# A change to a kernel

A Trainium2 kernel in raw Bass. Each change is traced through the code before it is run; then its result is given, and at the end why.

## The inputs

From the reference program:

~~~python
kernel_name = 'mk_cond_resid_d2_seqx_r4_a6ac93'
_drawn_inputs = setup_inputs
def setup_inputs(seed: int=0):
    np.random.seed(seed)
    _w = jnp.asarray
    def _rec_inputs():
        import jax
        import jax.numpy as jnp
        _rk = jax.random.key(seed)
        x = -0.000125 + 0.9999 * jax.random.normal(jax.random.fold_in(_rk, 1), (2, 1024, 256), jnp.float32)
        _lenS = 1024 - jax.random.randint(jax.random.fold_in(_rk, 7), (2,), 0, max(1, 1024 // 4) + 1, jnp.int32)
        _lenS2 = 1024 - jax.random.randint(jax.random.fold_in(_rk, 8), (2,), 0, max(1, 1024 // 4) + 1, jnp.int32)
        cond_1024 = 0.00513981 + 1.0024 * jax.random.normal(jax.random.fold_in(_rk, 11), (2, 256), jnp.float32)
        return (x, cond_1024)
    x, cond_1024 = _rec_inputs()
    def _L0_cond_setup():
        import jax, jax.numpy as jnp
        import numpy as np
        IN_FEATURES = 256
        OUT_FEATURES = 256
        BATCH = 32
        SEQ = 256
        EPS = 1e-08
        key = jax.random.key(seed)
        k1, k2, k3 = jax.random.split(key, 3)
        Efou = jax.random.normal(k1, (BATCH, SEQ, IN_FEATURES), dtype=jnp.float32)
        y = jax.random.normal(k2, (BATCH, IN_FEATURES), dtype=jnp.float32)
        weight = jax.random.normal(k3, (IN_FEATURES, OUT_FEATURES), dtype=jnp.float32)
        return {'Efou': Efou, 'y': y, 'weight': weight}
    _L0_cond_all = _L0_cond_setup()
    _L0_cond_in = {k: v for k, v in _L0_cond_all.items() if k in ('weight',)}
    del _L0_cond_all
    def _L1_cond_setup():
        import jax, jax.numpy as jnp
        import numpy as np
        import math
        N, T, D, H = (64, 128, 256, 256)
        key = jax.random.key(seed)
        k1, k2, k3, k4 = jax.random.split(key, 4)
        x = jax.random.normal(k1, (N, T, D), dtype=jnp.float32)
        h0 = jax.random.normal(k2, (N, H), dtype=jnp.float32)
        Wx = jax.random.normal(k3, (D, 4 * H), dtype=jnp.float32) / math.sqrt(D)
        Wh = jax.random.normal(k4, (H, 4 * H), dtype=jnp.float32) / math.sqrt(H)
        b = jnp.zeros((4 * H,), dtype=jnp.float32)
        return {'x': x, 'h0': h0, 'Wx': Wx, 'Wh': Wh, 'b': b}
    _L1_cond_all = _L1_cond_setup()
    _L1_cond_in = {k: v for k, v in _L1_cond_all.items() if k in ('Wx', 'Wh', 'b')}
    del _L1_cond_all
    return {'x': x, 'cond_1024': cond_1024, 'L0_cond_weight': _L0_cond_in['weight'], 'L1_cond_Wx': _L1_cond_in['Wx'], 'L1_cond_Wh': _L1_cond_in['Wh'], 'L1_cond_b': _L1_cond_in['b']}
def setup_inputs(seed=0):
    import zlib
    import numpy as np
    out = dict(_drawn_inputs(seed))
    spreads = {'L1_cond_b': (0.0, 0.355)}
    factors = {}
    for name, (base, spread) in spreads.items():
        noise = np.random.default_rng([zlib.crc32(name.encode()), seed]).standard_normal(out[name].shape)
        drawn = base * np.exp(spread * noise) if base else spread * noise
        out[name] = jnp.asarray(drawn.astype(out[name].dtype))
    for name, factor in factors.items():
        out[name] = (out[name] * factor).astype(out[name].dtype)
    return out
~~~

## The kernel

This version passes the check below. Parts that the changes do not touch are left out, as marked.

~~~python
from contextlib import ExitStack
import concourse.bass as bass
from concourse import mybir
F32 = mybir.dt.float32
F16 = mybir.dt.float16
BF16 = mybir.dt.bfloat16
U32 = mybir.dt.uint32
ALU = mybir.AluOpType
ACT = mybir.ActivationFunctionType
AX = mybir.AxisListType
P = 128
BANK = 512
# ... lines 13 to 18 stand in the diff
EXPONENT = 0x7F800000
GATE_I, GATE_F, GATE_O, GATE_G = range(4)
I_BANK, G_SUM, F_BANK, O_BANK, G_BANK, FO_SUM, CELL, O_REST = range(8)
BANK_OF_GATE = (I_BANK, F_BANK, O_BANK, G_BANK)
def cond_resid_lstm(nc, x, cond, w, wx, wh, bias, out):
    B, T, D = x.shape
    K = D // P
    M = wx.shape[1] // P
# ... lines 27 to 36 stand in the diff
        def sem(name):
            return ctx.enter_context(nc.semaphore(name))
        x_rows = sb("x_rows", [P, B * NT, D])
        w_sb = sb("w_sb", [P, K, D])
        wx_sb = sb("wx_sb", [P, K, G * D])
        wh_sb = sb("wh_sb", [P, K, G * D])
        small_rows = sb("small_rows", [NSMALL, P])
        ident = sb("ident", [P, P])
        ident_b = sb("ident_b", [P, P], BF16)
        ones_row = sb("ones_row", [1, P])
        small = sb("small", [P, NSMALL])
        ys = sb("ys", [P, B, K])
        ys2 = sb("ys2", [P, B, K])
        w2 = sb("w2", [P, K, D])
        wy = sb("wy", [P, B, K, D])
        var = sb("var", [P, CB])
        root = sb("root", [P, CB])
        d0 = sb("d0", [P, CB])
        d_tmp = sb("d_tmp", [P, 3, CB])
        d_sb = sb("d_sb", [P, CB])
        wmax = sb("wmax", [P, 1])
        wmax1 = sb("wmax1", [1, 2])
        scales_row = sb("scales_row", [1, 2])
        scales = sb("scales", [P, 2])
        w_scale = sb("w_scale", [P, 1])
        bias_s = sb("bias_s", [P, M])
        h0wh = sb("h0wh", [P, M, B])
        xt = sb("xt", [P, K, B, T])
        xw = sb("xw", [P, M, B, T])
        wh_s = sb("wh_s", [P, K, G * D])
        wh_p = sb("wh_p", [P, 2, K, G * D], F16)
        ring = sb("ring", [P, UNROLL, G, 3, CB], BF16)
        rest = sb("rest", [P, M * B, HALF])
        hring = sb("hring", [P, UNROLL, CB])
        sig_f = sb("sig_f", [P, CB])
        scan_in = sb("scan_in", [P, 6 * CB + 2 + 2])
        scan_a = scan_in[:, 0:3 * CB].rearrange("p (c s) -> p c s", s=3)
        scan_b = scan_in[:, 3 * CB + 2:6 * CB + 2].rearrange("p (c s) -> p c s", s=3)
        sig_ig = scan_in[:, 2:6 * CB + 2].rearrange("p (h c s) -> p h c s", h=2, s=3)[:, :, :, 0]
        scan_h = sb("scan_h", [P, CB, 3])
        h_parts = sb("h_parts", [P, 2, CB, 3], F16)
        y_tile = sb("y_tile", [P, K * B, P])
        y_rows = sb("y_rows", [P, B, D])
        psum = ctx.enter_context(nc.psum_tensor("psum", [P, 8, BANK], F32))
        banks = [psum[:, i, :] for i in range(8)]
        pre_f = banks[FO_SUM][:, 0:CB]
        pre_o = banks[FO_SUM][:, CB:CB + B]
# ... lines 84 to 89 stand in the diff
        s_zero, s_ident, s_identb, s_ones = sem("s_zero"), sem("s_ident"), sem("s_identb"), sem("s_ones")
        s_filled = sem("s_filled")
        s_act, s_dve = sem("s_act"), sem("s_dve")
        s_ys2, s_w2, s_wy = sem("s_ys2"), sem("s_w2"), sem("s_wy")
        s_wh2, s_wx2 = sem("s_wh2"), sem("s_wx2")
        s_wmax, s_scales = sem("s_wmax"), sem("s_scales")
        s_chain = sem("s_chain")
        s_bias, s_var, s_whs = sem("s_bias"), sem("s_var"), sem("s_whs")
        s_wh_hi, s_wh_lo, s_start = sem("s_wh_hi"), sem("s_wh_lo"), sem("s_start")
        s_table = sem("s_table")
        s_pool = sem("s_pool")
        ring_full, ring_used = sem("ring_full"), sem("ring_used")
        hring_saved, pool_seen = sem("hring_saved"), sem("pool_seen")
        h_hi, h_lo, h_all = sem("h_hi"), sem("h_lo"), sem("h_all")
        f_mm, g_mm = sem("f_mm"), sem("g_mm")
        o0_mm, o_mm = sem("o0_mm"), sem("o_mm")
        f_sum, o0_sum = sem("f_sum"), sem("o0_sum")
# ... lines 107 to 123 stand in the diff
        def read_out(g):
            who = groups[g][1]
            return (s_act if who == "act" else s_dve), sum(1 for _, e in groups[:g + 1] if e == who)
        def last_read(kind, n=None):
            found = {}
            for g, (what, who) in enumerate(groups):
                if what[0] == kind and (n is None or what[3] == n):
                    found[who] = read_out(g)
            return list(found.values())
        block = ctx.enter_context(nc.Block())
        @block.sync
        def _(sp):
            sp.dma_start(small_rows[0:B * K, :], cond.rearrange("b (k p) -> (b k) p", p=P)).then_inc(s_small, 16)
            sp.dma_start(small_rows[B * K:NSMALL, :], bias.rearrange("(m p) -> m p", p=P)).then_inc(s_small, 16)
            sp.dma_start(wh_sb[:, :, :], wh.rearrange("(k p) o -> p k o", p=P)).then_inc(s_wh, 16)
            tiles = BANK // P
            for n in range(NB):
                for b in range(B):
                    sp.dma_start(x_rows[:, b * NT + n * tiles:b * NT + (n + 1) * tiles, :],
                                 x[b, n * BANK:(n + 1) * BANK].rearrange("(n p) d -> p n d", p=P)).then_inc(s_x[b][n], 16)
            sp.dma_start(wx_sb[:, :, :], wx.rearrange("(k p) o -> p k o", p=P)).then_inc(s_wx, 16)
            def store(n):
                sp.dma_start(out[:, n * P:(n + 1) * P, :].rearrange("b t d -> t b d"), y_rows[:, :, :]).then_inc(s_out, 16)
            for n in range(NT - 1):
                sp.wait_ge(y_read, B * K * (n + 1))
                store(n)
            for b in range(B):
                sp.wait_ge(y_act, b + 1)
                sp.wait_ge(y_dve, b + 1)
                sp.dma_start(out[b, (NT - 1) * P:T, :], y_rows[:, b, :]).then_inc(s_out, 16)
            sp.wait_ge(s_out, 16 * (1 + NT - 1 + B))
        @block.gpsimd
        def _(pool):
# ... lines 157 to 162 left out
            nc.gpsimd.tensor_copy(ident_b[:, :], ident[:, :]).then_inc(s_identb, 1)
            xw_t = xw[:, :, :, :].rearrange("p m b t -> p (m b) t")
            xt_t = xt[:, :, :, :].rearrange("p k b t -> p (k b) t")
            def parts(half, part):
                return ring[:, half * HALF:(half + 1) * HALF, :, part, :].rearrange("p s g c -> p g c s")
            def by_gate(ap):
                return ap.rearrange("p (g c) s -> p g c s", g=G)
            def settle():
                pool.wait_ge(s_pool, 1)
                pool.sem_inc(s_pool, -1)
            def split(half, t0):
                src = by_gate(xw_t[:, :, bass.ds(t0, HALF)])
                res = by_gate(rest[:, :, :])
                nc.gpsimd.tensor_copy(parts(half, 0), src).then_inc(s_pool, 1)
                settle()
                nc.gpsimd.tensor_tensor(res, src, parts(half, 0), ALU.subtract).then_inc(s_pool, 1)
                settle()
                nc.gpsimd.tensor_copy(parts(half, 1), res).then_inc(s_pool, 1)
                settle()
                nc.gpsimd.tensor_tensor(parts(half, 2), res, parts(half, 1), ALU.subtract).then_inc(ring_full, 1)
            def save(half, t0):
                now = xt_t[:, :, bass.ds(t0, HALF)]
                nc.gpsimd.tensor_tensor(now, now, hring[:, half * HALF:(half + 1) * HALF, :].rearrange("p s c -> p c s"),
                                        ALU.add).then_inc(hring_saved, 1)
            nc.gpsimd.memset(rest[:, 0, 0:1], 0.0).then_inc(hring_saved, 2)
            pool.wait_ge(s_wx, 16)
            nc.gpsimd.tensor_scalar(wx_sb[:, :, GATE_G * D:G * D], wx_sb[:, :, GATE_G * D:G * D], 2.0, None, ALU.mult).then_inc(s_wx2, 1)
# ... lines 190 to 202 stand in the diff
                    pool.wait_ge(ring_used, 1)
                    pool.sem_inc(ring_used, -1)
                    split(half, t + UNROLL + half * HALF)
                    pool.wait_ge(h_all, t + (half + 1) * HALF)
# ... lines 207 to 221 stand in the diff
                save(half, T - UNROLL + half * HALF)
        @block.tensor
        def _(pe):
            def start_group(what):
                g = order[what]
                if g >= 8:
                    pe.wait_ge(*read_out(g - 8))
                return banks[g % 8]
            def mm(out_, lhs, rhs, first, last):
                return nc.tensor.matmul(out_, lhs, rhs, start=first, stop=last, skip_group_check=True)
            pe.wait_ge(s_ident, 1)
            pe.wait_ge(s_small, 32)
            nc.tensor.transpose(start_group(("small",))[:, 0:NSMALL], small_rows[:, :],
                                ident[0:NSMALL, 0:NSMALL]).then_inc(s_filled, 1)
            bank = start_group(("var",))
            pe.wait_ge(s_ys2, 1)
            pe.wait_ge(s_w2, 1)
            for m in range(K):
                for k in range(K):
                    last = mm(bank[:, m * B:(m + 1) * B], w2[:, k, m * P:(m + 1) * P], ys2[:, :, k], m == 0 and k == 0, k == K - 1)
            last.then_inc(s_filled, 1)
            def transpose_x(n):
                for b in range(B):
                    pe.wait_ge(s_x[b][n], 16)
                    for k in range(K):
                        bank = start_group(("xt", b, k, n))
                        for j in range(BANK // P):
# ... lines 249 to 263 stand in the diff
            h0 = small[:, 0:B * K].rearrange("p (b k) -> p b k", k=K)
            for m in range(M):
                for k in range(K):
                    last = mm(bank[:, m * B:(m + 1) * B], wh_sb[:, k, m * P:(m + 1) * P], h0[:, :, k], m == 0 and k == 0, k == K - 1)
            last.then_inc(s_filled, 1)
            bank = start_group(("wmax",))
            pe.wait_ge(s_wmax, 1)
            nc.tensor.transpose(bank[0:1, 0:P], wmax[:, :], ident[:, :]).then_inc(s_filled, 1)
            transpose_x(0)
            bank = start_group(("scales",))
            pe.wait_ge(s_scales, 2)
            pe.wait_ge(s_ones, 1)
            mm(bank[:, 0:2], ones_row[:, :], scales_row[:, :], True, True).then_inc(s_filled, 1)
# ... lines 277 to 296 stand in the diff
            pe.wait_ge(s_identb, 1)
            def apart(gate, first, last):
                return banks[BANK_OF_GATE[gate]][:, 2 * B * first:2 * B * last].rearrange("p (c q b) -> p c q b", q=2, b=B)
            def together(bank, first, last):
                return banks[bank][:, B * first:B * last].rearrange("p (c b) -> p c b", b=B)
            def in_ring(gate, u, part, first, last):
                return ring[:, u, gate, part, B * first:B * last].rearrange("p (c b) -> p c b", b=B)
            def input_apart(gate, u, first, last):
                columns = apart(gate, first, last)
                mm(columns.rearrange("p c q b -> p q c b"), ident_b[:, :],
                   ring[:, u, gate, 0:2, B * first:B * last].rearrange("p q (c b) -> p q c b", b=B), True, True)
                return mm(columns[:, :, 0, :], ident_b[:, :], in_ring(gate, u, 2, first, last), False, True)
            def input_together(gate, bank, u, first, last):
                for part in range(3):
                    mm_ = mm(together(bank, first, last), ident_b[:, :], in_ring(gate, u, part, first, last), part == 0, True)
                return mm_
            def products(gate, bank, h_part, first, last):
                for c in range(first, last):
                    m = gate * K + c
                    for k in range(K):
                        for w_part in range(2):
                            mm_ = mm(together(bank, c, c + 1)[:, 0, :], wh_p[:, w_part, k, m * P:(m + 1) * P],
                                     h_parts[:, h_part, k * B:(k + 1) * B, 2], False, True)
                return mm_
            def products_apart(gate, first, last):
                for c in range(first, last):
                    m = gate * K + c
                    for k in range(K):
                        for w_part in range(2):
                            mm_ = mm(apart(gate, c, c + 1)[:, 0, :, :], wh_p[:, w_part, k, m * P:(m + 1) * P],
                                     h_parts[:, :, k * B:(k + 1) * B, 2], False, True)
# ... lines 328 to 337 stand in the diff
                    input_apart(GATE_F, u, 0, K)
                    input_apart(GATE_G, u, 0, K)
                    input_together(GATE_I, I_BANK, u, 0, K)
                    pe.wait_ge(o_act, t + u + 1)
                    input_apart(GATE_O, u, 0, 1)
                    last = input_together(GATE_O, O_REST, u, 1, K)
                    if u % HALF == HALF - 1:
                        last.then_inc(ring_used, 1)
                    pe.wait_ge(h_hi, t + u + 1)
# ... lines 347 to 371 stand in the diff
                    last = nc.tensor.transpose(banks[B * b + k][:, 0:P], xt[:, k, b, T - P:T], ident[:, :])
                last.then_inc(y_filled, 1)
        @block.vector
        def _(dve):
            chain = [0]
            def link(ins):
                chain[0] += 1
                ins.then_inc(s_chain, 1)
                dve.wait_ge(s_chain, chain[0])
            def group(what):
                dve.wait_ge(s_filled, order[what] + 1)
                return bank_of(what)
            dve.wait_ge(*read_out(order[("small",)]))
            link(nc.vector.tensor_scalar(ys[:, :, :], small[:, 0:B * K].rearrange("p (b k) -> p b k", k=K),
                                         1.0 / float(D) ** 0.5, None, ALU.mult))
            nc.vector.tensor_tensor(ys2[:, :, :], ys[:, :, :], ys[:, :, :], ALU.mult).then_inc(s_ys2, 1)
            dve.wait_ge(s_w, 16)
            nc.vector.tensor_tensor(w2[:, :, :], w_sb[:, :, :], w_sb[:, :, :], ALU.mult).then_inc(s_w2, 1)
            dve.wait_ge(s_wh, 16)
            nc.vector.tensor_scalar(wh_sb[:, :, GATE_G * D:G * D], wh_sb[:, :, GATE_G * D:G * D], 2.0, None, ALU.mult).then_inc(s_wh2, 1)
            nc.vector.tensor_scalar(small[:, B * K + GATE_G * K:NSMALL], small[:, B * K + GATE_G * K:NSMALL],
                                    2.0, None, ALU.mult).then_inc(s_wh2, 1)
            dve.wait_ge(s_wh2, 2)
            nc.vector.tensor_reduce(wmax[:, :], wh_sb[:, :, :], AX.XY, ALU.max, apply_absolute_value=True).then_inc(s_wmax, 1)
            for b in range(B):
                for k in range(K):
                    nc.vector.tensor_scalar(wy[:, b, k, :], w_sb[:, k, :], ys[:, b, k:k + 1], None, ALU.mult).then_inc(s_wy, 1)
            bank = group(("var",))
            nc.vector.tensor_scalar(var[:, :], bank[:, 0:CB], EPS, None, ALU.add).then_inc(s_dve, 1)
            def read_x(n):
# ... lines 402 to 416 stand in the diff
            link(nc.vector.reciprocal(d0[:, :], root[:, :]))
            link(nc.vector.tensor_tensor(d_tmp[:, 0, :], d0[:, :], d0[:, :], ALU.mult))
            link(nc.vector.tensor_tensor(d_tmp[:, 1, :], d_tmp[:, 0, :], var[:, :], ALU.mult))
            link(nc.vector.tensor_scalar(d_tmp[:, 2, :], d_tmp[:, 1, :], -0.5, 1.5, ALU.mult, ALU.add))
            link(nc.vector.tensor_tensor(d_sb[:, :], d_tmp[:, 2, :], d0[:, :], ALU.mult))
            bank = group(("wmax",))
            nc.vector.tensor_reduce(wmax1[:, 0:1], bank[0:1, 0:P], AX.X, ALU.max).then_inc(s_dve, 1)
            dve.wait_ge(*read_out(order[("wmax",)]))
            link(nc.vector.tensor_scalar(wmax1[:, 0:1], wmax1[:, 0:1], 4.0, None, ALU.max))
            link(nc.vector.tensor_scalar(wmax1[:, 0:1].bitcast(U32), wmax1[:, 0:1].bitcast(U32), EXPONENT, None, ALU.bitwise_and))
            link(nc.vector.tensor_scalar(wmax1[:, 1:2].bitcast(U32), wmax1[:, 0:1].bitcast(U32), EXPONENT, None, ALU.bitwise_xor))
            nc.vector.tensor_scalar(scales_row[:, 0:1], wmax1[:, 1:2], 2.0 ** (W_TOP - 1 + H_SCALE), None, ALU.mult).then_inc(s_scales, 1)
            nc.vector.tensor_scalar(scales_row[:, 1:2], wmax1[:, 0:1], 2.0 ** -(W_TOP + H_SCALE), None, ALU.mult).then_inc(s_scales, 1)
            read_x(0)
            bank = group(("scales",))
            nc.vector.tensor_copy(scales[:, :], bank[:, 0:2]).then_inc(s_dve, 1)
            dve.wait_ge(*read_out(order[("scales",)]))
            nc.vector.tensor_scalar(w_scale[:, :], scales[:, 0:1], 2.0 ** -H_SCALE, None, ALU.mult).then_inc(s_bias, 1)
# ... lines 435 to 442 stand in the diff
            link(nc.vector.memset(scan_h[:, :, :], 0.0))
# ... lines 444 to 462 stand in the diff
            def parts_of(gate, chunks):
                return banks[BANK_OF_GATE[gate]][:, 0:2 * B * chunks].rearrange("p (c q b) -> p c b q", b=B, q=2)
            def by_chunk(ap):
                return ap.rearrange("p (c b) -> p c b", b=B)
            def flat(ap):
                return ap.rearrange("p c s -> p (c s)")
            dve.sem_inc(f_sum, 1)
            dve.sem_inc(o0_sum, 1)
            with dve.Fori(0, T // UNROLL) as i:
                t = i * UNROLL
                for u in range(UNROLL):
                    step = dve.snap(t + u + 2)
                    both = dve.snap((t + u + 1) * 2)
                    dve.wait_ge(f_mm, step)
                    nc.vector.tensor_reduce(by_chunk(pre_f), parts_of(GATE_F, K), AX.X, ALU.add).then_inc(f_sum, 1)
                    dve.wait_ge(g_mm, step)
                    nc.vector.tensor_reduce(by_chunk(pre_g), parts_of(GATE_G, K), AX.X, ALU.add).then_inc(ig_in, 1)
                    dve.wait_ge(f_act, step)
                    nc.vector.tensor_tensor(scan_b[:, :, 2], sig_f[:, :], cell[:, :, 2], ALU.mult).then_inc(cell_in, 1)
                    dve.wait_ge(o0_mm, step)
                    nc.vector.tensor_reduce(by_chunk(pre_o), parts_of(GATE_O, 1), AX.X, ALU.add).then_inc(o0_sum, 1)
                    dve.wait_ge(cell_in, both)
                    nc.vector.tensor_tensor_scan(flat(cell), flat(scan_a), flat(scan_b),
                                                 0.0, ALU.mult, ALU.add).then_inc(c_done, 1)
                    dve.wait_ge(t_done, step)
                    nc.vector.scalar_tensor_tensor(out=h_parts[:, 0, :, 2], in0=scan_h[:, :, 1], scalar=2.0 ** H_SCALE,
                                                   in1=scan_h[:, :, 2], op0=ALU.mult, op1=ALU.mult).then_inc(h_hi, 1)
                    dve.wait_ge(h_hi, step)
                    nc.vector.tensor_tensor_scan(flat(h_parts[:, 1, :, :]), flat(scan_h[:, :, :]), flat(h_parts[:, 0, :, :]),
                                                 0.0, ALU.mult, ALU.subtract).then_inc(h_lo, 1)
                    if u % HALF == 0:
                        dve.wait_ge(hring_saved, 2 * i + u // HALF + 1)
                    nc.vector.tensor_tensor(hring[:, u, :], scan_h[:, :, 1], scan_h[:, :, 2], ALU.mult).then_inc(h_all, 1)
            dve.wait_ge(s_out, 16 * NT)
            for b in range(B):
                dve.wait_ge(y_filled, b + 1)
                nc.vector.tensor_copy(y_rows[:, b, 0:P], banks[B * b][:, 0:P]).then_inc(y_dve, 1)
        @block.scalar
        def _(act):
            act.dma_start(w_sb[:, :, :], w.rearrange("(k p) o -> p k o", p=P)).then_inc(s_w, 16)
            def group(what):
                act.wait_ge(s_filled, order[what] + 1)
                return bank_of(what)
            bank = group(("small",))
            nc.scalar.copy(small[:, :], bank[:, 0:NSMALL]).then_inc(s_act, 1)
            def read_x(n):
                for b in range(B):
                    bank = group(("xt", b, 1, n))
                    nc.scalar.copy(xt[:, 1, b, n * BANK:(n + 1) * BANK], bank[:, :]).then_inc(s_act, 1)
            def load_tables():
                nc.scalar.activation(sig_f[:, 0:1], scales[:, 0:1], ACT.Sigmoid).then_inc(s_table, 1)
                nc.scalar.activation(sig_f[:, 1:2], scales[:, 0:1], ACT.Tanh).then_inc(o_act, 1)
            act.wait_ge(*read_out(order[("var",)]))
            nc.scalar.activation(root[:, :], var[:, :], ACT.Sqrt).then_inc(s_var, 1)
            for n in range(NB):
                read_x(n)
            act.wait_ge(s_wh2, 1)
# ... lines 520 to 539 stand in the diff
                    step = act.snap(t + u + 2)
                    both = act.snap((t + u + 1) * 2)
                    act.wait_ge(f_sum, step)
                    nc.scalar.activation(sig_f[:, :], pre_f, ACT.Sigmoid, scale=unscale).then_inc(f_act, 1)
                    act.wait_ge(ig_in, both)
                    nc.scalar.activation(sig_ig, pre_ig, ACT.Sigmoid, scale=unscale).then_inc(cell_in, 1)
                    act.wait_ge(o0_sum, step)
                    nc.scalar.activation(scan_h[:, 0:B, 1], pre_o, ACT.Sigmoid, scale=unscale).then_inc(o0_act, 1)
                    act.wait_ge(o_mm, step)
# ... lines 549 to 566 stand in the diff
                nc.scalar.copy(y_rows[:, b, P:D], banks[B * b + 1][:, 0:P]).then_inc(y_act, 1)
_INS = ['x', 'cond_1024', 'L0_cond_weight', 'L1_cond_Wx', 'L1_cond_Wh', 'L1_cond_b']
_OUTS = [((2, 1024, 256), 'float32')]
def kernel(**inputs):
    import numpy as _np
    import concourse.bacc as _bacc
    from concourse import mybir as _mybir
    from concourse.bass_utils import run_bass_kernel_spmd as _run
    nc = _bacc.Bacc("TRN2", target_bir_lowering=False, num_devices=1)
    arrays, args = {}, []
    for name in _INS:
        a = _np.ascontiguousarray(inputs[name])
        arrays[f"in_{name}_dram"] = a
        args.append(nc.dram_tensor(f"in_{name}_dram", a.shape, _mybir.dt.from_np(a.dtype), kind="ExternalInput").ap())
    for i, (shape, dtype) in enumerate(_OUTS):
        dt = _mybir.dt.from_np(_np.dtype(dtype))
        args.append(nc.dram_tensor(f"out_{i}_dram", shape, dt, kind="ExternalOutput").ap())
    cond_resid_lstm(nc, *args)
    r = _run(nc, [arrays], core_ids=[0])
    got = tuple(r.results[0][f"out_{i}_dram"] for i in range(len(_OUTS)))
    return got[0]
~~~

## The check

Each version is built for the chip and then run in the instruction-level simulator with its race detector on. The run must end, and the outputs must be finite and agree with the reference within bounds. A version can fail by a data race, a semaphore race, a deadlock, NaN or inf, wrong values, a read of memory that it has not written, or a refusal by the build. The simulator fills memory that was never written with NaN and refuses most reads of bytes that still belong to an earlier tile.

## Change 1, to the kernel above

~~~diff
--- before.py
+++ after.py
@@ -13,6 +13,8 @@
 UNROLL = 8
 HALF = UNROLL // 2
 EPS = 1e-8
+LEAD = 128
+SPAN = 32
 TILE_STEP = 2
 H_SCALE = 12
 W_TOP = 14
@@ -27,10 +29,16 @@
     G = M // K
     CB = K * B
     NT = T // P
-    TI = P // UNROLL
+    NI = T // UNROLL
+    SPANS = (T - LEAD) // SPAN
+    SI = K * M // UNROLL
+    TI = P // UNROLL // 2
+    T0 = NI - NT * TI
     NB = T // BANK
     NSMALL = B * K + M
-    assert D == K * P and G == 4 and T % BANK == 0 and T % UNROLL == 0
+    assert D == K * P and G == 4 and T % BANK == 0 and T % UNROLL == 0 and T == LEAD + SPANS * SPAN and B * LEAD <= BANK
+    assert K == 2 and (SI + 1) * UNROLL <= LEAD and SI * UNROLL <= SPAN and SPANS * SI < T0
+    assert all((T0 + n * TI) * UNROLL >= (n + 1) * P for n in range(NT - 1))
     with ExitStack() as ctx:
         def sb(name, shape, dt=F32):
             return ctx.enter_context(nc.sbuf_tensor(name, shape, dt))
@@ -84,6 +92,7 @@
         pre_g = banks[G_SUM][:, 0:CB]
         pre_ig = psum[:, I_BANK:G_SUM + 1, 0:CB]
         turned = banks[G_SUM][:, BANK - P:BANK]
+        span_now = banks[G_SUM][:, BANK - B * SPAN:BANK].rearrange("p (b t) -> p b t", b=B)
         cell = banks[CELL][:, 0:3 * CB].rearrange("p (c s) -> p c s", s=3)
         s_x = [[sem(f"s_x{b}_{n}") for n in range(NB)] for b in range(B)]
         s_w, s_wx, s_wh, s_small = sem("s_w"), sem("s_wx"), sem("s_wh"), sem("s_small")
@@ -107,17 +116,21 @@
         ig_in = sem("ig_in")
         f_act, o0_act, o_act = sem("f_act"), sem("o0_act"), sem("o_act")
         cell_in, c_done, t_done = sem("cell_in"), sem("c_done"), sem("t_done")
+        span_mm, span_read = sem("span_mm"), sem("span_read")
         y_whole, y_turned, y_read = sem("y_whole"), sem("y_turned"), sem("y_read")
         y_filled, y_act, y_dve, s_out = sem("y_filled"), sem("y_act"), sem("y_dve"), sem("s_out")
-        def per_bank(kind, n):
-            return [((kind, b, k, n), "act" if kind == "xt" and k else "dve") for b in range(B) for k in range(K)]
+        def per_bank(kind, b, n):
+            return [((kind, b, k, n), "act" if kind == "xt" and k else "dve") for k in range(K)]
+        places = [(b, n) for n in range(NB) for b in range(B)]
         groups = [(("small",), "act"), (("var",), "dve"), (("h0wh",), "dve"), (("wmax",), "dve")]
-        groups += per_bank("xt", 0) + [(("scales",), "dve")]
-        for n in range(1, NB):
-            groups += per_bank("xt", n)
-        for n in range(NB):
-            groups += per_bank("x1", n)
-        groups += [(("xw", b, m, n), "act" if m % 2 else "dve") for n in range(NB) for b in range(B) for m in range(M)]
+        for b, n in places:
+            groups += per_bank("xt", b, n)
+            if (b, n) == places[B - 1]:
+                groups += [(("scales",), "dve")]
+        for b, n in places[:-1]:
+            groups += per_bank("x1", b, n)
+        groups += [(("xw", m), "act" if m % 2 else "dve") for m in range(M)]
+        groups += per_bank("x1", *places[-1])
         order = {what: g for g, (what, _) in enumerate(groups)}
         def bank_of(what):
             return banks[order[what] % 8]
@@ -190,13 +203,11 @@
             pool.wait_ge(s_whs, 1)
             pool.wait_ge(s_wh_hi, 1)
             nc.gpsimd.tensor_tensor(wh_p[:, 1, :, :], wh_s[:, :, :], wh_p[:, 0, :, :], ALU.subtract).then_inc(s_wh_lo, 1)
-            for s, v in last_read("xw", 0):
+            for s, v in last_read("xw"):
                 pool.wait_ge(s, v)
             pool.wait_ge(s_start, 1)
             split(0, 0)
             split(1, HALF)
-            for s, v in last_read("xw"):
-                pool.wait_ge(s, v)
             def iteration(i):
                 t = i * UNROLL
                 for half in range(2):
@@ -207,15 +218,24 @@
                     pool.sem_inc(pool_seen, 1)
                     save(half, t + half * HALF)
             pool.sem_inc(y_turned, 1)
+            with pool.Fori(0, SPANS) as n:
+                pool.wait_ge(span_read, n * M + 1)
+                pool.sem_inc(pool_seen, 1)
+                for part in range(SI):
+                    iteration(pool.snap(n * SI + part))
+            pool.wait_ge(span_read, SPANS * M + 1)
+            pool.sem_inc(pool_seen, 1)
+            with pool.Fori(SPANS * SI, T0) as i:
+                iteration(i)
             with pool.Fori(0, NT - 1) as n:
-                with pool.Fori(0, TI) as i:
-                    iteration(pool.snap(n * TI + i))
-                pool.wait_ge(hring_saved, n * (2 * TI) + (2 * TI + 2))
+                pool.wait_ge(hring_saved, n * (2 * TI) + (2 * T0 + 2))
                 pool.sem_inc(pool_seen, 1)
                 pool.wait_ge(y_turned, n * (B * K) + 1)
                 pool.sem_inc(pool_seen, 1)
                 nc.gpsimd.tensor_copy(y_tile[:, :, :], xt_t[:, :, bass.ds(n * P, P)]).then_inc(y_whole, 1)
-            with pool.Fori((NT - 1) * TI, T // UNROLL - 1) as i:
+                with pool.Fori(0, TI) as i:
+                    iteration(pool.snap(n * TI + i + T0))
+            with pool.Fori(NI - TI, NI - 1) as i:
                 iteration(i)
             for half in range(2):
                 pool.wait_ge(h_all, T - UNROLL + (half + 1) * HALF)
@@ -249,15 +269,14 @@
                             last = nc.tensor.transpose(bank[:, j * P:(j + 1) * P],
                                                        x_rows[:, b * NT + n * (BANK // P) + j, k * P:(k + 1) * P], ident[:, :])
                         last.then_inc(s_filled, 1)
-            def project_x(n):
+            def project_x(b, n):
                 for s, v in last_read("xt", n):
                     pe.wait_ge(s, v)
-                for b in range(B):
-                    for m in range(K):
-                        bank = start_group(("x1", b, m, n))
-                        for k in range(K):
-                            last = mm(bank[:, :], wy[:, b, k, m * P:(m + 1) * P], xt[:, k, b, n * BANK:(n + 1) * BANK], k == 0, k == K - 1)
-                        last.then_inc(s_filled, 1)
+                for m in range(K):
+                    bank = start_group(("x1", b, m, n))
+                    for k in range(K):
+                        last = mm(bank[:, :], wy[:, b, k, m * P:(m + 1) * P], xt[:, k, b, n * BANK:(n + 1) * BANK], k == 0, k == K - 1)
+                    last.then_inc(s_filled, 1)
             bank = start_group(("h0wh",))
             pe.wait_ge(s_wh2, 1)
             pe.wait_ge(*read_out(order[("small",)]))
@@ -277,20 +296,20 @@
             for n in range(1, NB):
                 transpose_x(n)
             pe.wait_ge(s_wy, B * K)
-            for n in range(NB):
-                project_x(n)
+            for b, n in places[:-1]:
+                project_x(b, n)
             pe.wait_ge(s_wx, 16)
             pe.wait_ge(s_wx2, 1)
-            for n in range(NB):
-                for s, v in last_read("x1", n):
-                    pe.wait_ge(s, v)
-                for b in range(B):
-                    for m in range(M):
-                        bank = start_group(("xw", b, m, n))
-                        for k in range(K):
-                            last = mm(bank[:, :], wx_sb[:, k, m * P:(m + 1) * P], xt[:, k, b, n * BANK:(n + 1) * BANK], k == 0, k == K - 1)
-                        last.then_inc(s_filled, 1)
-            for s, v in last_read("xw"):
+            for s, v in last_read("x1", 0):
+                pe.wait_ge(s, v)
+            for m in range(M):
+                bank = start_group(("xw", m))
+                for k in range(K):
+                    last = mm(bank[:, 0:B * LEAD].rearrange("p (b t) -> p b t", b=B), wx_sb[:, k, m * P:(m + 1) * P],
+                              xt[:, k, :, 0:LEAD], k == 0, k == K - 1)
+                last.then_inc(s_filled, 1)
+            project_x(*places[-1])
+            for s, v in last_read("xw") + last_read("x1"):
                 pe.wait_ge(s, v)
             pe.wait_ge(s_wh_hi, 1)
             pe.wait_ge(s_wh_lo, 1)
@@ -328,10 +347,13 @@
                 return mm_
             for gate_mm in (f_mm, g_mm, o0_mm, o_mm):
                 pe.sem_inc(gate_mm, 1)
-            def iteration(i, n=None):
+            def iteration(i, n=None, part_of_span=None):
                 t = i * UNROLL
+                tile = n is not None and part_of_span is None
                 for u in range(UNROLL):
                     part = u - TILE_STEP
+                    if part_of_span is not None:
+                        m, k = divmod(part_of_span * UNROLL + u, K)
                     if u % HALF == 0:
                         pe.wait_ge(ring_full, 2 * i + u // HALF + 1)
                     pe.wait_ge(c_done, t + u + 1)
@@ -347,25 +369,38 @@
                     products(GATE_I, I_BANK, 0, 0, K)
                     pe.wait_ge(h_lo, t + u + 1)
                     products_apart(GATE_F, 0, K).then_inc(f_mm, 1)
-                    if n is not None and 0 < part <= B * K:
-                        pe.wait_ge(y_read, n * (B * K) + (part - B * K))
+                    if tile and 0 < part <= B * K:
+                        pe.wait_ge(y_read, n * (B * K) + part)
+                    if part_of_span is not None and k == 0:
+                        pe.wait_ge(span_read, n * M + (m + 1))
                     products_apart(GATE_G, 0, K).then_inc(g_mm, 1)
                     products(GATE_I, I_BANK, 1, 0, K).then_inc(ig_in, 1)
                     products_apart(GATE_O, 0, 1).then_inc(o0_mm, 1)
                     products(GATE_O, O_REST, 0, 1, K)
                     products(GATE_O, O_REST, 1, 1, K).then_inc(o_mm, 1)
-                    if n is not None and 0 <= part < B * K:
+                    if part_of_span is not None:
+                        pe.wait_ge(cell_in, (t + u + 1) * 2)
+                        last = mm(span_now, wx_sb[:, k, m * P:(m + 1) * P], xt[:, k, :, bass.ds(n * SPAN + LEAD, SPAN)],
+                                  k == 0, k == K - 1)
+                        if k == K - 1:
+                            last.then_inc(span_mm, 1)
+                    if tile and 0 <= part < B * K:
                         b, k = divmod(part, K)
                         if part == 0:
-                            pe.wait_ge(y_whole, n)
+                            pe.wait_ge(y_whole, n + 1)
                         pe.wait_ge(cell_in, (t + u + 1) * 2)
                         nc.tensor.transpose(turned, y_tile[:, k * B + b, :], ident[:, :]).then_inc(y_turned, 1)
-            with pe.Fori(0, TI) as i:
+            with pe.Fori(0, SPANS) as n:
+                for part in range(SI):
+                    iteration(pe.snap(n * SI + part), n, part)
+            with pe.Fori(SPANS * SI, T0) as i:
                 iteration(i)
-            with pe.Fori(1, NT) as n:
-                iteration(pe.snap(n * TI), n)
+            with pe.Fori(0, NT - 1) as n:
+                iteration(pe.snap(n * TI + T0), n)
                 with pe.Fori(1, TI) as i:
-                    iteration(pe.snap(n * TI + i))
+                    iteration(pe.snap(n * TI + i + T0))
+            with pe.Fori(NI - TI, NI) as i:
+                iteration(i)
             pe.wait_ge(hring_saved, 2 + T // HALF)
             for b in range(B):
                 for k in range(K):
@@ -402,15 +437,14 @@
                 for b in range(B):
                     bank = group(("xt", b, 0, n))
                     nc.vector.tensor_copy(xt[:, 0, b, n * BANK:(n + 1) * BANK], bank[:, :]).then_inc(s_dve, 1)
-            def add_projection(n):
+            def add_projection(b, n):
                 for s, v in last_read("xt", n):
                     dve.wait_ge(s, v)
-                for b in range(B):
-                    dve.wait_ge(s_filled, order[("x1", b, K - 1, n)] + 1)
-                    for m in range(K):
-                        now = xt[:, m, b, n * BANK:(n + 1) * BANK]
-                        nc.vector.scalar_tensor_tensor(out=now, in0=bank_of(("x1", b, m, n))[:, :], scalar=d_sb[:, m * B + b:m * B + b + 1],
-                                                       in1=now, op0=ALU.mult, op1=ALU.add).then_inc(s_dve, 1)
+                dve.wait_ge(s_filled, order[("x1", b, K - 1, n)] + 1)
+                for m in range(K):
+                    now = xt[:, m, b, n * BANK:(n + 1) * BANK]
+                    nc.vector.scalar_tensor_tensor(out=now, in0=bank_of(("x1", b, m, n))[:, :], scalar=d_sb[:, m * B + b:m * B + b + 1],
+                                                   in1=now, op0=ALU.mult, op1=ALU.add).then_inc(s_dve, 1)
             bank = group(("h0wh",))
             nc.vector.tensor_copy(h0wh[:, :, :], bank[:, 0:M * B].rearrange("p (m b) -> p m b", b=B)).then_inc(s_dve, 1)
             dve.wait_ge(s_var, 1)
@@ -435,8 +469,17 @@
             nc.vector.tensor_scalar(bias_s[:, :], small[:, B * K:NSMALL], scales[:, 0:1], None, ALU.mult).then_inc(s_bias, 1)
             for n in range(1, NB):
                 read_x(n)
-            for n in range(NB):
-                add_projection(n)
+            for b, n in places[:-1]:
+                add_projection(b, n)
+            dve.wait_ge(s_bias, 2)
+            for m in range(0, M, 2):
+                bank = group(("xw", m))
+                nc.vector.tensor_scalar(xw[:, m, :, 0:LEAD], bank[:, 0:B * LEAD].rearrange("p (b t) -> p b t", b=B),
+                                        scales[:, 0:1], bias_s[:, m:m + 1], ALU.mult, ALU.add).then_inc(s_dve, 1)
+            for s, v in last_read("xw"):
+                dve.wait_ge(s, v)
+            nc.vector.scalar_tensor_tensor(out=xw[:, :, :, 0], in0=h0wh[:, :, :], scalar=scales[:, 0:1],
+                                           in1=xw[:, :, :, 0], op0=ALU.mult, op1=ALU.add).then_inc(s_start, 1)
             link(nc.vector.memset(scan_in[:, :], 0.0))
             nc.vector.memset(scan_a[:, :, 1], 2.0)
             nc.vector.memset(scan_b[:, :, 1], -1.0)
@@ -444,19 +487,8 @@
             link(nc.vector.memset(h_parts[:, :, :, :], 0.0))
             nc.vector.memset(h_parts[:, 0, :, 0], -2.0 ** H_SCALE).then_inc(h_hi, 1)
             dve.wait_ge(h_hi, 1)
-            dve.wait_ge(s_bias, 2)
-            for n in range(NB):
-                for b in range(B):
-                    for m in range(0, M, 2):
-                        bank = group(("xw", b, m, n))
-                        nc.vector.tensor_scalar(xw[:, m, b, n * BANK:(n + 1) * BANK], bank[:, :], scales[:, 0:1],
-                                                bias_s[:, m:m + 1], ALU.mult, ALU.add).then_inc(s_dve, 1)
-                if n == 0:
-                    for s, v in last_read("xw", 0):
-                        dve.wait_ge(s, v)
-                    nc.vector.scalar_tensor_tensor(out=xw[:, :, :, 0], in0=h0wh[:, :, :], scalar=scales[:, 0:1],
-                                                   in1=xw[:, :, :, 0], op0=ALU.mult, op1=ALU.add).then_inc(s_start, 1)
-            for s, v in last_read("xw"):
+            add_projection(*places[-1])
+            for s, v in last_read("x1"):
                 dve.wait_ge(s, v)
             nc.vector.memset(pre_f, 0.0).then_inc(h_lo, 1)
             nc.vector.memset(cell, 0.0).then_inc(c_done, 1)
@@ -520,20 +552,18 @@
             act.wait_ge(s_bias, 2)
             nc.scalar.activation(wh_p[:, 0, :, :], wh_sb[:, :, :], ACT.Copy, scale=w_scale[:, :]).then_inc(s_wh_hi, 1)
             nc.scalar.activation(wh_s[:, :, :], wh_sb[:, :, :], ACT.Copy, scale=w_scale[:, :]).then_inc(s_whs, 1)
-            for n in range(NB):
-                for b in range(B):
-                    for m in range(1, M, 2):
-                        bank = group(("xw", b, m, n))
-                        nc.scalar.activation(xw[:, m, b, n * BANK:(n + 1) * BANK], bank[:, :], ACT.Identity,
-                                             bias=bias_s[:, m:m + 1], scale=scales[:, 0:1]).then_inc(s_act, 1)
-                        if n == NB - 1 and b == B - 1 and m == 1:
-                            load_tables()
+            for m in range(1, M, 2):
+                bank = group(("xw", m))
+                nc.scalar.activation(xw[:, m, :, 0:LEAD], bank[:, 0:B * LEAD].rearrange("p (b t) -> p b t", b=B), ACT.Identity,
+                                     bias=bias_s[:, m:m + 1], scale=scales[:, 0:1]).then_inc(s_act, 1)
+            load_tables()
             unscale = act.alloc_register("unscale")
             act.reg_load(unscale, scales[0:1, 1:2].bitcast(U32))
             act.sem_inc(f_act, 1)
             act.sem_inc(t_done, 1)
             act.sem_inc(s_out, 16)
-            def iteration(i, n=None):
+            act.sem_inc(span_read, 1)
+            def iteration(i, n=None, part_of_span=None):
                 t = i * UNROLL
                 for u in range(UNROLL):
                     part = u - TILE_STEP
@@ -549,18 +579,28 @@
                     nc.scalar.activation(scan_h[:, B:CB, 1], banks[O_REST][:, B:CB], ACT.Sigmoid, scale=unscale).then_inc(o_act, 1)
                     act.wait_ge(c_done, step)
                     nc.scalar.activation(scan_h[:, :, 2], cell[:, :, 2], ACT.Tanh).then_inc(t_done, 1)
-                    if n is not None and 0 <= part < B * K:
+                    if part_of_span is not None and u % K == K - 1:
+                        m = (part_of_span * UNROLL + u) // K
+                        act.wait_ge(span_mm, n * M + (m + 1))
+                        nc.scalar.activation(xw[:, m, :, bass.ds(n * SPAN + LEAD, SPAN)], span_now, ACT.Identity,
+                                             bias=bias_s[:, m:m + 1], scale=scales[:, 0:1]).then_inc(span_read, 1)
+                    if n is not None and part_of_span is None and 0 <= part < B * K:
                         b, k = divmod(part, K)
                         if part == 0:
-                            act.wait_ge(s_out, n * 16)
-                        act.wait_ge(y_turned, n * (B * K) + (part + 2 - B * K))
+                            act.wait_ge(s_out, (n + 1) * 16)
+                        act.wait_ge(y_turned, n * (B * K) + (part + 2))
                         nc.scalar.copy(y_rows[:, b, k * P:(k + 1) * P], turned).then_inc(y_read, 1)
-            with act.Fori(0, TI) as i:
+            with act.Fori(0, SPANS) as n:
+                for part in range(SI):
+                    iteration(act.snap(n * SI + part), n, part)
+            with act.Fori(SPANS * SI, T0) as i:
                 iteration(i)
-            with act.Fori(1, NT) as n:
-                iteration(act.snap(n * TI), n)
+            with act.Fori(0, NT - 1) as n:
+                iteration(act.snap(n * TI + T0), n)
                 with act.Fori(1, TI) as i:
-                    iteration(act.snap(n * TI + i))
+                    iteration(act.snap(n * TI + i + T0))
+            with act.Fori(NI - TI, NI) as i:
+                iteration(i)
             act.wait_ge(s_out, 16 * NT)
             for b in range(B):
                 act.wait_ge(y_filled, b + 1)
~~~

### Trace

1. Hunks in order.
- Constants: `LEAD = 128`, `SPAN = 32`.
- Sizes: B=2, K=2, M=8, CB=4, NT=8, NB=2, NI=128, SPANS=896/32=28, SI=2, TI=8, T0=128−64=64; new asserts.
- `span_now`: bank G_SUM (bank 1), columns 448..511, as [b, 32].
- Semaphores `span_mm`, `span_read`; new group order, `xw` groups now `("xw", m)`.
- Pool: `last_read("xw")` before the splits; span loop; tile loop rebased on T0.
- PE: `project_x(b, n)`; lead `xw` matmuls; last place projected after them.
- PE loop: span matmul, `span_read` wait, `y_read` and `y_whole` counts.
- DVE: `add_projection(b, n)`, lead read-out, last projection moved after the memsets.
- ACT: lead read-out, `load_tables()`, `span_read` seed, span read-out, tile counts.

2. Asserts. 128+28·32=1024; B·LEAD=256≤512; 24≤128; 16≤32; 56<64; (64+8n)·8=512+64n ≥ 128n+128 for n≤6, with equality (896) at n=6. All hold. Four semaphore or view names are added and no SBUF.

3. Groups. places=(0,0),(1,0),(0,1),(1,1). Indices: 0–3 small things, 4–7 xt n=0, 8 scales, 9–12 xt n=1, 13–18 x1 of three places, 19–26 xw, 27–28 x1 (1,1). This matches PE's issue order, since `transpose_x` runs b then k. DVE reads 13–18, then 19, 21, 23, 25, then 27, 28, in group order, so `read_out` counts match. `last_read("x1", 0)` tests `what[0]` first, so the two-element `("xw", m)` is never indexed at 3. It gives group 16, covering both batches for t<512. Group 27 reuses bank 3 after the read of 19 and group 28 bank 4 after 20 (ACT), through `start_group`. No cycle arises.

4. Bank clearing before the loop. PE waits on `last_read("xw") + last_read("x1")`. DVE `memset(pre_f)` (bank 5, group 21) and `memset(cell)` (bank 6, group 22, ACT) come after DVE's waits on `last_read("xw")` and `last_read("x1")`. Does `load_tables()` read `scales` unordered? `act.wait_ge(s_bias, 2)` precedes it, and those increments follow DVE's wait on the scales copy. Its `o_act` increment still happens once.

5. Span operands. `span_now` is fp32 PSUM, 64 columns in one bank. `xt[:, k, :, bass.ds(...)]` is a register-offset moving operand; ranges run 128..159 at n=0 and 992..1023 at n=27. Span n covers steps 16n..16n+15; m=(8·part+u)//2 runs 0..7 with k=u%2. `xt` holds x1 everywhere, because PE waited on group 28. Does `save` overwrite those columns first? Pool saves columns below 16n+16 during span n, under 32n+128. Later saves of columns 128+ of span n: column 32n+128 is saved only after `h_all` passes it, which needs its `xw`, hence the finished span matmuls. The order is closed by `span_read`.

6. Accumulation in bank 1. k=0 at step u has `start`, k=1 at step u+1 has none. Does another `first_mm` hit bank 1 between them? I_BANK=0, F_BANK=2, O_BANK=3, G_BANK=4 and O_REST=7 carry the gate matmuls. The Trainium skill, PSUM — Partial Sum Buffer, states that VectorE writes neither set nor clear the written-bits, so the `pre_g` reduce leaves the partial sum alone. The `turned` transpose overlaps columns 448..511, but runs from iteration 64, after spans end at 55.

7. Bank 1 conflicts, step s=t+u. The users are the DVE `pre_g` write, the ACT `sig_ig` read, the span matmul and the ACT span read.
- Span matmul after `cell_in ≥ 2(s+1)`: each step adds one from DVE and one from `sig_ig`. Step s+1's increments need PE's later `f_mm`, so the count means both step-s increments, and `pre_g` precedes `sig_ig` through `ig_in`.
- Next `pre_g` write after the span matmul: it waits on `g_mm` of step s+1. The Trainium skill, TensorE: Matmul & The Clock Gate, states that matmuls complete in program order, so the earlier span matmul is done.
- ACT span read at odd s waits `span_mm ≥ n·8+m+1`. Is the DVE write at s+1 behind it? Step s+1 has k=0 and PE waits `span_read ≥ n·8+m'+1` before `products_apart(GATE_G…)`. With the seed of 1, m'=1, n=0 needs 2, the read of m=0; n=1, m'=0 needs 9, eight reads. Closed.
- ACT span read against `sig_ig`: same engine, both reads.

8. The last span read. n=27, m=7, step 447, raises `span_read` to 225. PE's largest wait is 27·8+7+1=224, at step 446. Step 448 belongs to iteration 56, run with `part_of_span` None, so PE issues no `span_read` wait there. Does another line order DVE's `pre_g` write at step 448 after ACT's read at 447?
- PE at 448 waits `c_done`, `o_act`, `h_hi`, `h_lo` ≥449. These derive from ACT's tanh (`t_done`) and O sigmoid, both issued before the span read, so they say nothing of it.
- PE waits `ring_full ≥ 113` at u=0. Pool's two first splits give 2, iteration j half h gives 2j+3+h, so 113 comes from iteration 55 half 0, before `pool.wait_ge(span_read, SPANS * M + 1)`. At u=4, 114 is iteration 55 half 1, also before it.
- DVE at 448: `f_mm`, then `g_mm`, then the write; `f_act` is waited only afterwards.
No chain exists. DVE writes columns 0..3 of bank 1 while ACT may read columns 448..511 on the same partitions. The PSUM page cited above states that two engines on one bank and quadrant collide even at disjoint columns. The old tile path covers this case with `part <= B * K`; the span path has no such trailing wait. This is an unordered bank access.

9. Pool and `xw`. Iteration i splits columns 8i+8..8i+15. In trip n, i≤2n+1 reaches 16n+23; `span_read ≥ 8n+1` gives columns below 128+32n. Enough. That wait needs PE at step 16n−1, whose ring halves came from trip n−1, so no cycle. At 225, PE step 447 needs `ring_full` 112, from iteration 54. `split` at i=126 reaches 1023.

10. Tile loop. `hring_saved` after iterations below i is 2+2i; n=0 waits 130 (i=64), n=6 waits 226 (i=112, columns below 896). Matches. `y_turned ≥ 4n+1` counts seed plus n tiles. ACT waits 4n+part+2; PE `y_read ≥ 4n+part`; `y_whole ≥ n+1`; `s_out ≥ 16(n+1)` counts seed plus n stores. Pool iterations cover 0..126, PE and ACT 0..127. The first transpose at step 514 follows `y_whole`, which pool raises after its 225 wait. Extra `hring_saved`, `ring_used` counts are unchanged. The loop headers between printed lines of ACT are left out only where the diff shows them unchanged.

11. Weighing. Values, counts and bounds close. One ordering is missing on every schedule: ACT's `span_now` read at step 447 against DVE's `pre_g` write at step 448 in bank 1. In time the read would usually finish first, and the bytes are disjoint, so a detector keyed on bytes or on actual overlap would stay silent. The careful waits inside the spans suggest bank-level checking. The forecast is a PSUM bank race; a pass is the alternative.

Verdict before the run: it fails with a data race (chance of passing: 38 in 100).

### Result

The version failed with a data race.

~~~text
PsumBankConflict: PSUM bank conflict (core 0): DVE WRITE(psum) and the earlier Activation READ(psum) both use PSUM bank 1, partitions 0-31, and nothing orders them: the earlier instruction is Activation instruction #2479 and engine DVE is only synchronized with Activation instructions through #2478.
Prior Instruction I-4474 : ACT Activation out=[dt.float32@xw_set:R[Activation_tmp_4472][[16384, 128], [1024, 2], [1, 32]]] in=[dt.float32@psum_set+960:[[4096, 128], [1, 64]], dt.float32@bias_s_set+7:[[8, 128], [1, 1]], dt.float32@scales_set:[[2, 128], [1, 1]], 0] func=ActivationFunctionType.Identity  update:S[span_read]++1
Current Instruction I-3952 : DVE TensorReduce wait:S[g_mm]>=R[DVE_tmp_3947] out=[dt.float32@psum_set+512:[[4096, 128], [1, 4]]] in=[dt.float32@psum_set+2048:[[4096, 128], [4, 2], [1, 2], [2, 2]]] op=AluOpType.add axis=AxisListType.X  update:S[ig_in]++1
~~~

## Trying a fix

Step 8 found this fault. The message's Activation #2479, reading bank 1 with `bias_s_set+7`, is the m=7 span read at step 447; the DVE `TensorReduce` waiting on `g_mm` is step 448's `pre_g` write. PE must wait for `span_read` 225 after the span loop.

~~~diff
--- before.py
+++ after.py
@@ -394,4 +394,5 @@
                 for part in range(SI):
                     iteration(pe.snap(n * SI + part), n, part)
+            pe.wait_ge(span_read, SPANS * M + 1)
             with pe.Fori(SPANS * SI, T0) as i:
                 iteration(i)
~~~

The seed and 28·8 reads raise `span_read` to exactly 225. PE waits before issuing step 448's `g_mm` increment, so DVE's write follows the last span read. That read needs only PE work already issued through step 447, so no cycle arises. Earlier odd-step reads keep their waits, and the tile path waits on `y_read`. The remaining risk is an ordering or count fault in the tile loop that this stop at step 448 hid. Chance of passing: 86 in 100.

The patched version passed the check.

The run reported no second fault behind the first one; the patched version was not run on a chip. The patch cures the fault and keeps the spans. It gives up PE's lead into step 448: the inputs and earlier products there also wait for the last read. "PE must wait for `span_read` 225 after the span loop" is too strong: DVE could itself wait for `span_read` 225 before step 448's `pre_g` write. On PE, the wait could also stand just before step 448's `products_apart(GATE_G, 0, K)`, which leaves the inputs and earlier products free.

## Why change 1 failed

The Trainium skill, PSUM — Partial Sum Buffer, gives the rule: two engines on one bank and quadrant collide even at disjoint columns, so an overlap on a chip brings an error status and mostly wrong data for the reader. Whether timing hides it was not run.

In the original kernel the `pre_g` reduce was ordered behind `sig_ig` through `cell_in` and `t_done`, and behind the `turned` copy by the `y_read` wait with `part <= B * K`.

The trace in hindsight. Step 8 decided it with the right pair; its counts (224, 225, `ring_full` 113 and 114 from iteration 55) hold. Step 2 is false in "Four semaphore or view names are added": there are three, `span_now`, `span_mm` and `span_read`. Step 8 is false for `c_done` in "These derive from ACT's tanh (`t_done`) and O sigmoid": `c_done` comes from DVE's scan after `cell_in`, fed by `sig_ig`, also issued before the span read, so the finding stands. The result settles step 11's doubt: for two engines in PSUM the detector checks order by bank and quadrant, not bytes or actual overlap. "the read would usually finish first" was a guess, not run. Step 10 is false in its last sentence, on ACT's loop headers: no ACT line is left out, since each stands in the listing or in the diff.

To carry over. When a PSUM access in one loop trip is guarded by a wait in the next trip, check that the last trip's access is also ordered, by a wait or a chain of waits, before another engine touches that bank and quadrant after the loop, even at other columns.
